# A change to a kernel

A Trainium2 kernel in raw Bass. Each change is traced through the code before it is run; then its result is given, and at the end why.

## The inputs

The reference program's inputs, by name, type and shape:

~~~text
x: float32 [8, 512, 256]
cond_256: float32 [8, 64]
cond_64: float32 [8, 64]
L0_cond_input_basis: float32 [64, 256]
L0_cond_mode_to_rank: float32 [64, 64]
L0_cond_output_basis: float32 [64, 256]
L0_ffn_router_w: float32 [256, 8]
L0_ffn_w1: float32 [8, 256, 512]
L0_ffn_w2: float32 [8, 512, 256]
L1_cond_q_right: float32 [4, 64]
L1_cond_spectral_gate: float32 [1, 1, 1, 64]
L1_ffn_wqkv: float32 [2, 256, 1536]
L1_ffn_q_scale: float32 [2, 64]
L1_ffn_k_scale: float32 [2, 64]
L1_ffn_wo: float32 [2, 512, 256]
L1_ffn_ln_g: float32 [2, 256]
L1_ffn_ln_b: float32 [2, 256]
L1_ffn_w1: float32 [2, 256, 1364]
L1_ffn_b1: float32 [2, 1364]
L1_ffn_w2: float32 [2, 682, 256]
L1_ffn_b2: float32 [2, 256]
~~~

## The kernel

This version passes the check below. Parts that the changes do not touch are left out, as marked.

~~~python
from contextlib import ExitStack
import concourse.bass as bass
from concourse import mybir
from concourse.alu_op_type import AluOpType as ALU
import numpy as np
F32 = mybir.dt.float32
BF16 = mybir.dt.bfloat16
U32 = mybir.dt.uint32
ACT = mybir.ActivationFunctionType
AX = mybir.AxisListType
P = 128
B, T, D = 8, 512, 256
DC = D // P
NW = T // P
K = 64
E, F = 8, 512
FC = F // P
TOP = 2
G = TOP * NW
TILES = TOP * B * T // P + E
PAIRS = TILES // 2
CH = B * NW
MW = K + E
N_MADE = 19
L = 2
H, DH = 8, 64
INNER = H * DH
IC = INNER // P
HID = D * 4 * 2 // 3
HJ = [P] * ((HID - P // 2) // P) + [(HID - P // 2) % P, P // 2]
NJ = len(HJ)
AT = [sum(HJ[:j]) for j in range(NJ)]
FULL = NJ - 2
GATE_AT = [HID + HJ[-1] + AT[j] for j in range(NJ - 1)] + [HID]
MASKED = -1.0e30
LN_EPS = 1e-5
NORM_FLOOR = 1e-24
LN_SHIFT = 2.0 ** 20
class Counter:
    def __init__(self, start=None):
        self.n = dict(start or {})
    def take(self, name, k):
        v = self.n.get(name, 0)
        self.n[name] = v + k
        return v
def window_start(s, l, w):
    return [dict(kind=kind, s=s, l=l, w=w) for kind in ("qkv", "rope", "square_sum", "norm", "turn")]
ORDERS = [line.split() for line in """
# ... lines 49 to 52 left out
""".strip().split("\n")]
def attention_steps(s, l, after, before=None):
    out = []
    for w in range(NW):
        following = window_start(s, l, w + 1) if w + 1 < NW else window_start(*after, 0) if after else []
        following = {x["kind"]: x for x in following}
        for name in ORDERS[w]:
# ... lines 60 to 65 left out
            if name.endswith("'"):
                at_ = (s, l, w - 1) if w else before and (*before, NW - 1)
            if at_:
                out.append(dict(kind=kind, s=at_[0], l=at_[1], w=at_[2], **(dict(g=int(g)) if g else {})))
    if after is None:
        for name in ORDERS[0]:
            if name.endswith("'"):
# ... lines 73 to 75 left out
def ffn_steps(s, l):
    def st(kind, **kw):
        return dict(kind=kind, s=s, l=l, **kw)
    out = [st("wo", c=c) for c in range(DC)] + [st("mean"), st("var"), st("hnorm")]
    out += [st("gate", j=j) for j in range(NJ)] + [st("gelu")]
    out += [st("value", j=j) for j in range(NJ - 1)] + [st("down", c=c) for c in range(DC)]
    return out
def load_steps(s):
    return [dict(kind="load", s=s), dict(kind="rotate", s=s)]
def pick_steps(s):
    return [dict(kind="pick", s=s, k=k) for k in range(TOP)]
def out_steps(s):
    return [dict(kind="out", s=s)]
FFN_AT = [4, 8, 12, 17, 17, 20, 20, 23, 26, 26, 28, 28, 33, 33, 33, 33, 35, 41, 49]
TAIL_AT = [18, 47, 60]
LOAD_AT = [8, 17, 26, 40]
VECTOR_LATER = dict(down=-2, fin=-3, hnorm=-2, mean=-2, out=-3, rr=1, score=-1, square_sum=-1, turn_p=-1, value=-1, var=-3, wo=-1)
SCALAR_LATER = dict(gate=1, gelu=6, load=1, mean=2, qkv=3, score=4, turn=1, var=3)
def own_order(steps, later):
    at = sorted(range(len(steps)), key=lambda n: (n + later.get(steps[n]["kind"], 0), n))
    return [steps[n] for n in at]
def place(attention, other, where):
    out, j = [], 0
    upto = before_next(attention)
    for i, x in enumerate(attention):
        while j < len(other) and min(where[j], upto) <= i:
            out.append(other[j])
            j += 1
        out.append(x)
    return out + other[j:]
def before_next(attention):
    found = [i for i, x in enumerate(attention) if x["kind"] == "qkv" and x["w"] == 0]
    return found[-1] if found else len(attention)
def head_of(g, hh):
    return 4 * (g // 2) + g % 2 + 2 * hh
USES = dict(qkv=3, turn=2, turn_r=1, wo=1, mean=1, var=1, gate=1, value=1, down=1, load=DC, rotate=DC, out=NW)
# ... lines 112 to 141 left out
    def section(att, after, before, other, where):
        return place(attention_steps(*att, after, before), other, where)
# ... lines 144 to 148 left out
    def front(picks):
        return (section((1, 0), (0, 1), (0, 0), ffn_steps(0, 0), ffn_at)
                + section((0, 1), (1, 1), (1, 0), picks + ffn_steps(1, 0), [0] * len(picks) + ffn_at))
# ... lines 152 to 161 left out
def build(nc, x, cond_256, cond_64, L0_cond_input_basis, L0_cond_mode_to_rank, L0_cond_output_basis,
# ... lines 163 to 166 left out
    NP = 3
    USE, WIN, GRP, FFN, OUTS = per["use"], per["win_qkv"], per["grp_pv"], per["ffn"], per["outs"]
    LOADS = per["load"]
    assert per["pick"] == LOADS
    assert USE % NP == 0 and WIN % 4 == 0 and GRP % 4 == 0
    ITER = B // 2
    hid_d = nc.dram_tensor("hid_rows", [P * CH, K], F32, kind="Internal").ap()
    w1p_d = nc.dram_tensor("w1_folded", [E * K, F], F32, kind="Internal").ap()
    slots_y = nc.dram_tensor("slots_y", [TILES * P, D], F32, kind="Internal").ap()
    SY = slots_y.rearrange("(u a p) d -> u p a d", p=P, a=2)
    x1 = nc.dram_tensor("x_after_moe", [B, P, NW, D], F32, kind="Internal").ap()
    with ExitStack() as whole:
        def scope(stack):
            return (lambda name, shape, dt=F32: stack.enter_context(nc.sbuf_tensor(name, shape, dt)),
                    lambda name, shape, dt=F32: stack.enter_context(nc.psum_tensor(name, shape, dt)),
                    lambda name: stack.enter_context(nc.semaphore(name)))
        sb, _, sem = scope(whole)
        ident = sb("ident", [P, P])
        mean_w = sb("mean_w", [P, P])
        ident_bf = sb("ident_bf", [P, P], BF16)
# ... lines 187 to 205 left out
        loaded = sem("loaded")
        small_b = sem("small_b")
        XROW = x.rearrange("b (w p) d -> b p w d", p=P)
        experts = ExitStack()
        sb_e = lambda name, shape, dt=F32: experts.enter_context(nc.sbuf_tensor(name, shape, dt))
        w1m = sb_e("w1m", [P, E, DC, F])
        w2m = sb_e("w2m", [P, E, FC, D])
        tile_w1 = sb_e("tile_w1", [1, TILES], U32)
        idx = sb_e("idx", [P, TILES], U32)
        tile_expert = sb_e("tile_expert", [1, TILES], U32)
        with ExitStack() as st:
            sb, ps, sem = scope(st)
            rw = sb("rw", [P, DC, E])
            basis = sb("basis", [K, D])
            basisT = sb("basisT", [P, DC, K])
            raw = sb("raw", [K, K])
            rawT = sb("rawT", [K, K])
            outb = sb("outb", [K, D])
            outbT = sb("outbT", [P, DC, K])
            c256 = sb("c256", [P, B])
            c64 = sb("c64", [K, B])
            aug = sb("aug", [K, 2 * K])
            row = sb("row", [K, 2 * K])
            below = sb("below", [K, K])
            small = sb("small", [K, 16])
            UT = sb("UT", [K, K])
            mtrT = sb("mtrT", [K, K])
            prod = sb("prod", [K, K])
            srow = sb("srow", [K, 1])
            cs = sb("cs", [K, B])
            base = sb("base", [K, MW])
            qr = sb("qr", [P, 4])
            nql = sb("nql", [P, 4])
            nqr = sb("nqr", [P, 4])
            ql = sb("ql", [P, 4])
            gate = sb("gate", [P, 1])
            ss = sb("ss", [P, 8])
            sq8 = sb("sq8", [P, 2, B])
            Lm = sb("Lm", [P, 4, 4])
            Rm = sb("Rm", [P, 4, 4])
            coef = sb("coef", [P, 4, 4])
            cterm = sb("cterm", [P, 4, 4])
            rtab = sb("rtab", [P, 4, NW, DH])
            sc = sb("sc", [P, L, 4, DH])
# ... lines 250 to 262 left out
            earlier = sb("earlier", [P, P], BF16)
# ... lines 264 to 267 left out
            sizes = [2 * B // 2 * MW, B // 2 * MW], [CH * E, CH * E] + [CH] * 6 + [B * G] * 3 + [TILES]
            starts = [[sum(of[:k]) for k in range(len(of))] for of in sizes]
            parts = [[late[i][:, a:a + n_] for a, n_ in zip(starts[i], sizes[i])] for i in range(2)]
            Z = parts[0][0][0:K, :].rearrange("p (a j n) -> p a j n", a=2, n=MW)
            M = parts[0][1].rearrange("p (j n) -> p j n", n=MW)
# ... lines 273 to 300 left out
            pb = ps("pb", [P, 512])
            rk = ps("rk", [P, 512])
            lnb_b = xb[:, 0, :]
            turn_bank = [tb, [xb[:, 2, :], xb[:, 3, :]]]
            proj_bank = [pb, xb[:, 1, :]]
            tok_bank = [xb[:, b, :] for b in range(4)] + [tb[0], tb[1], pb, rk]
            basis_in = sem("basis_in")
            small_in = sem("small_in")
            small_late = sem("small_late")
            made = sem("made")
            pe_prep = sem("pe_prep")
            v_prep = sem("v_prep")
            p_prep = sem("p_prep")
            a_prep = sem("a_prep")
            x_in = [sem(f"x_in{i}") for i in range(3)]
            x_full = sem("x_full")
            x_copied = sem("x_copied")
            proj_full = sem("proj_full_r")
            projT_done = sem("projT_done")
            w1p_full = sem("w1p_full")
            w1p_copied = sem("w1p_copied")
            w1p_stored = [sem(f"w1p_stored{i}") for i in range(4)]
            lnb_full = sem("lnb_full")
            UT_full = sem("UT_full")
            UT_copied = sem("UT_copied")
            mtr_full = sem("mtr_full")
            mtr_copied = sem("mtr_copied")
            z_ready = sem("z_ready")
            m_full = sem("m_full")
            m_ready = sem("m_ready")
            tok_full = sem("tok_full")
            lg_taken = sem("lg_taken")
            hid_taken = sem("hid_taken")
            hid_stored = sem("hid_stored")
            hits_ready = sem("hits_ready")
            gap_done = sem("gap_done")
            exp_done = sem("exp_done_a")
            totals_full = sem("totals_full")
            totals_ready = sem("totals_ready")
            count_full = sem("count_full")
            spread_ready = sem("spread_ready")
            rank_full = sem("rank_full")
            hot_ready = sem("hot_ready")
            hot_used = sem("hot_used")
            chunk_copied = sem("chunk_copied")
            N_SMALL = 8
            N_LATE = 16
            PREP_QN = 5
            N_POOL = 28
            ROUND = 1.5 * 2.0 ** 23
            with nc.Block() as block:
                @block.sync
                def _(sp):
                    n = [0, 0]
                    def small_load(dst, src, what=small_in):
                        sp.dma_start(dst, src, allow_slow_non_contiguous=True).then_inc(what, 16)
                        n[what is small_late] += 1
                    def load_x(b):
                        sp.dma_start(xin[b % 3][:, :, :], XROW[b]).then_inc(x_in[b % 3], 16)
                    sp.dma_start(raw[:, :], L0_cond_mode_to_rank).then_inc(basis_in, 16)
                    sp.dma_start(basis[:, :], L0_cond_input_basis).then_inc(basis_in, 16)
                    sp.dma_start(outb[:, :], L0_cond_output_basis).then_inc(basis_in, 16)
                    for b in range(3):
                        load_x(b)
                    for half in range(2):
                        small_load(c256[half * K:(half + 1) * K, :], cond_256.rearrange("b k -> k b"))
                        small_load(qr[half * K:(half + 1) * K, :], L1_cond_q_right.rearrange("q k -> k q"))
                        small_load(gate[half * K:(half + 1) * K, :],
                                   L1_cond_spectral_gate.rearrange("a b c k -> k (a b c)"))
                    small_load(c64[:, :], cond_64.rearrange("b k -> k b"))
                    small_load(rw[:, :, :], L0_ffn_router_w.rearrange("(c p) e -> p c e", p=P))
                    def load_w1(e):
                        sp.dma_start(w1m[:, e, :, :], L0_ffn_w1[e].rearrange("(c p) f -> p c f", p=P)
                                     ).then_inc(expert_w1, 16)
# ... lines 375 to 391 left out
                    small_load(b2[:, :, :], L1_ffn_b2.rearrange("l (c p) -> p l c", p=P), small_late)
                    assert n == [N_SMALL, N_LATE], n
                    for e in range(E):
                        sp.dma_start(w2m[:, e, :, :], L0_ffn_w2[e].rearrange("(c p) d -> p c d", p=P)
                                     ).then_inc(expert_w2, 16)
                    for l in range(L):
                        src = L1_ffn_w1[l].rearrange("(c p) n -> p c n", p=P)
                        for to, at_, n_ in ((0, 0, HID), (HID, HID + AT[-1], HJ[-1]), (HID + HJ[-1], HID, AT[-1])):
                            sp.dma_start(w1[:, l, :, to:to + n_], src[:, :, at_:at_ + n_]).then_inc(layer_weights, 16)
                    for l in range(L):
                        sp.dma_start(wqkv[:, l, :, :], L1_ffn_wqkv[l].rearrange("(c p) n -> p c n", p=P)
# ... lines 403 to 417 left out
                def _(pool):
                    pool.memset(ident[:, :], 0.0).then_inc(made, 1)
                    pool.memset(ones[:, :], 1.0).then_inc(made, 1)
                    pool.memset(below[:, :], 0.0).then_inc(made, 1)
                    pool.memset(mask[:, :, :], 0.0).then_inc(made, 1)
                    pool.memset(earlier[:, :], 1.0).then_inc(made, 1)
# ... lines 424 to 446 left out
                    def pool_step(ins):
                        n[0] += 1
                        ins.then_inc(p_prep, 1)
                        pool.wait_ge(p_prep, n[0])
# ... lines 451 to 463 left out
                    QN = n[0]
# ... lines 465 to 473 left out
                    W_, X_, Y_, Z_ = 0, 1, 2, 3
# ... lines 475 to 509 left out
                    pool_step(pool.tensor_copy(offset[:, :], off_i[:, :]))
                    assert n[0] == N_POOL, n[0]
                    pool.wait_ge(small_late, 16 * N_LATE)
                    for l in range(L):
                        for kind in range(4):
                            last = pool.tensor_tensor(tabs[:, l, kind, :, :], rtab[:, kind, :, :],
                                                   sc[:, l, kind, :].unsqueeze(1).to_broadcast([P, NW, DH]), ALU.mult)
                @block.tensor
                def _(pe):
# ... lines 519 to 521 left out
                    def done(mm):
                        n[0] += 1
                        mm.then_inc(pe_prep, 1)
                    done(pe.matmul(rk[0:K, 0:K], raw[:, :], raw[:, :], start=True, stop=True))
                    done(pe.transpose(pb[0:K, 0:K], raw[:, :], ident[0:K, 0:K]))
                    for c in range(DC):
                        pe.transpose(tb[0][:, c * K:(c + 1) * K], outb[:, c * P:(c + 1) * P], ident[0:K, 0:K])
                    for c in range(DC):
                        mm = pe.transpose(tb[1][:, c * K:(c + 1) * K], basis[:, c * P:(c + 1) * P], ident[0:K, 0:K])
                    done(mm)
                    assert n[0] == 3
                    def turn_x(b, c):
                        pe.wait_ge(x_in[b % 3], 16 * (b // 3) + 16)
                        if b >= 2:
                            pe.wait_ge(x_copied, DC * (b - 2) + c + 1)
                        for w in range(NW):
                            mm = pe.transpose(turn_bank[b % 2][c][:, w * P:(w + 1) * P],
                                              xin[b % 3][:, w, c * P:(c + 1) * P], ident[:, :])
                        mm.then_inc(x_full, 1)
                    def proj(b, c):
                        if c == 0:
                            pe.wait_ge(x_copied, DC * b + DC)
                            if b >= 2:
                                pe.wait_ge(projT_done, b - 1)
                        half = slice(b % 2 * K, b % 2 * K + K)
                        mm = pe.matmul(proj_bank[b % 2][half, :], basisT[:, c, :], xT[b % 2][:, c, :],
                                       start=(c == 0), stop=(c == DC - 1))
                        if c == DC - 1:
                            mm.then_inc(proj_full, 1)
                    def fold(e, c):
                        if c == 0:
                            pe.wait_ge(expert_w1, 16 * E)
                            pe.wait_ge(projT_done, B)
                            if e >= 2:
                                pe.wait_ge(w1p_copied, e - 1)
                        mm = pe.matmul(proj_bank[e % 2][0:K, :], outbT[:, c, :], w1m[:, e, c, :],
                                       start=(c == 0), stop=(c == DC - 1))
                        if c == DC - 1:
                            mm.then_inc(w1p_full, 1)
                    def router_product():
                        for c in range(DC):
                            mm = pe.matmul(lnb_b[0:K, K:K + E], outbT[:, c, :], rw[:, c, :],
                                           start=(c == 0), stop=(c == DC - 1))
                        mm.then_inc(lnb_full, 1)
                    beside = [(turn_x, 0, 0), (turn_x, 0, 1)]
                    for b in range(B):
                        if b + 1 < B:
                            beside += [(turn_x, b + 1, 0), (turn_x, b + 1, 1)]
                        beside += [(proj, b, 0), (proj, b, 1)]
                    beside += [(fold, e, c) for e in range(E) for c in range(DC)]
                    for k in range(K):
                        pe.wait_ge(v_prep, 3 + 3 * k)
                        pe.matmul(rk[0:K, k:K + k + 1], ident[0:K, k:k + 1].to_broadcast([K, K]), aug[:, k:K + k + 1],
                                  start=True, stop=True).then_inc(pe_prep, 1)
                        if k >= 4 and beside:
                            do, which, c = beside.pop(0)
                            do(which, c)
                    assert not beside
                    pe.wait_ge(small_in, 16 * N_SMALL)
                    router_product()
                    base_v = 3 + 3 * K
                    pe.wait_ge(v_prep, base_v)
                    pe.transpose(rk[0:K, 0:K], aug[:, K:2 * K], ident[0:K, 0:K]).then_inc(UT_full, 1)
                    pe.wait_ge(UT_copied, 1)
                    pe.wait_ge(w1p_copied, E)
                    pe.matmul(pb[0:K, 0:K], UT[:, :], rawT[:, :], start=True, stop=True).then_inc(mtr_full, 1)
                    pe.wait_ge(z_ready, 1)
                    for par in range(2):
                        mm = pe.matmul(xb[par * K:(par + 1) * K, 0, 0:B // 2 * MW], mtrT[:, :],
                                       Z[:, par, :, :].rearrange("p j n -> p (j n)"), start=True, stop=True)
                    mm.then_inc(m_full, 1)
                    pe.wait_ge(m_ready, 1)
                    for j in range(B // 2):
                        for w in range(NW):
                            for par in range(2):
                                half = slice(par * K, par * K + K)
                                mm = pe.matmul(tok_bank[2 * j + par][:, w * MW:(w + 1) * MW],
                                               projT[half, j, w * P:(w + 1) * P], M[half, j, :], start=True, stop=True)
                                if w == NW - 1:
                                    mm.then_inc(tok_full, 1)
                    all_hits = hits[:, :, :, :, :].rearrange("p b k w e -> p (b k w) e")
                    pe.wait_ge(hits_ready, 1)
                    pe.wait_ge(hid_taken, 3)
                    for e in range(E):
                        mm = pe.matmul(xb[0:K, 1, e:e + 1], all_hits[:, :, e], ones_bf[:, 0:1], start=True, stop=True)
                    mm.then_inc(totals_full, 1)
                    ranks = xb[:, 0, :]
                    pe.matmul(ranks, earlier[:, :], all_hits.rearrange("p g e -> p (g e)"), start=True, stop=False)
                    pe.wait_ge(totals_ready, 1)
                    pe.matmul(xb[:, 1, 2 * E:3 * E], ones_bf[0:K, :], totals[:, :], start=True, stop=True
                              ).then_inc(count_full, 1)
                    pe.wait_ge(spread_ready, 1)
                    pe.matmul(ranks, ones_bf[0:K, :], spread[:, :, :].rearrange("p g e -> p (g e)"),
                              start=False, stop=True).then_inc(rank_full, 1)
                    for b in range(B):
                        pe.wait_ge(hot_ready, b + 1)
                        for g in range(G):
                            mm = pe.matmul(xb[:, 2, 0:2 * TILES], hot_row[b % 2][:, :, g],
                                           hot_id[b % 2][:, :, :, g].rearrange("p a t -> p (a t)"),
                                           start=(b == 0 and g == 0), stop=(b == B - 1 and g == G - 1))
                        mm.then_inc(hot_used, 1)
                @block.vector
                def _(v):
                    n = [0]
                    def step(ins):
                        n[0] += 1
                        ins.then_inc(v_prep, 1)
                        v.wait_ge(v_prep, n[0])
                    v.wait_ge(made, N_MADE)
                    v.wait_ge(pe_prep, 3)
                    v.tensor_copy(rawT[:, :], pb[0:K, 0:K])
                    v.tensor_copy(basisT[:, :, :], tb[1][:, 0:DC * K].rearrange("p (c k) -> p c k", c=DC))
                    v.tensor_copy(outbT[:, :, :], tb[0][:, 0:DC * K].rearrange("p (c k) -> p c k", c=DC))
                    v.tensor_copy(aug[:, K:2 * K], ident[0:K, 0:K])
                    step(v.tensor_scalar(prod[:, :], ident[0:K, 0:K], 1e-4, None, ALU.mult))
                    step(v.tensor_tensor(aug[:, 0:K], rk[0:K, 0:K], prod[:, :], ALU.add))
                    v.tensor_copy(base[:, 0:K], ident[0:K, 0:K])
                    step(v.memset(small[:, :], 0.0))
                    for k in range(K):
                        step(v.tensor_scalar(small[:, 1:2], aug[:, k:k + 1], below[:, k:k + 1], None, ALU.mult))
                        live = slice(k, K + k + 1)
                        v.wait_ge(pe_prep, 3 + k + 1)
                        v.reciprocal(small[:, 0:1], rk[0:K, k:k + 1])
                        step(v.tensor_scalar(row[:, live], rk[0:K, live], small[:, 1:2], None, ALU.mult))
                        step(v.scalar_tensor_tensor(aug[:, live], row[:, live], small[:, 0:1], aug[:, live],
                                                    ALU.mult, ALU.add))
                    step(v.tensor_tensor(row[:, 0:K], aug[:, 0:K], ident[0:K, 0:K], ALU.mult))
                    step(v.tensor_reduce(small[:, 2:3], row[:, 0:K], AX.X, ALU.add))
                    v.wait_ge(UT_full, 1)
                    v.tensor_copy(UT[:, :], rk[0:K, 0:K]).then_inc(UT_copied, 1)
                    v.wait_ge(lnb_full, 1)
                    v.tensor_copy(base[:, K:MW], lnb_b[0:K, K:K + E])
                    v.wait_ge(a_prep, 4)
                    step(v.tensor_scalar(small[:, 5:6], small[:, 4:5], small[:, 4:5], small[:, 2:3],
                                         ALU.mult, ALU.mult))
                    step(v.tensor_scalar(small[:, 6:7], small[:, 5:6], -0.5, 1.5, ALU.mult, ALU.add))
                    v.wait_ge(mtr_full, 1)
                    step(v.tensor_tensor(prod[:, :], pb[0:K, 0:K], rawT[:, :], ALU.mult))
                    v.tensor_copy(mtrT[:, :], pb[0:K, 0:K])
                    step(v.tensor_reduce(small[:, 9:10], prod[:, :], AX.X, ALU.add))
                    step(v.tensor_scalar(small[:, 7:8], small[:, 9:10], 0.0, 2.0, ALU.is_ge, ALU.mult))
                    step(v.tensor_scalar(small[:, 8:9], small[:, 7:8], -1.0, small[:, 6:7], ALU.add, ALU.mult))
                    step(v.tensor_scalar(srow[:, :], small[:, 8:9], small[:, 4:5], None, ALU.mult))
                    step(v.tensor_scalar(cs[:, :], c64[:, :], srow[:, 0:1], None, ALU.mult))
                    for par in range(2):
                        last = v.tensor_tensor(Z[:, par, :, :],
                                               base[:, :].unsqueeze(1).to_broadcast([K, B // 2, MW]),
                                               cs[:, par:B:2].unsqueeze(2).to_broadcast([K, B // 2, MW]), ALU.mult)
                    last.then_inc(z_ready, 1)
                    v.wait_ge(m_full, 1)
                    for par in range(2):
                        half = slice(par * K, par * K + K)
                        last = v.tensor_tensor(M[half, :, :],
                                               xb[half, 0, 0:B // 2 * MW].rearrange("p (j n) -> p j n", j=B // 2),
                                               c256[half, par:B:2].unsqueeze(2).to_broadcast([K, B // 2, MW]), ALU.mult)
                    last.then_inc(m_ready, 1)
                    for b in range(B):
# ... lines 679 to 685 left out
                    def best(of, k, biggest):
                        step(v.tensor_reduce(biggest[:, :], of[:, :, :], AX.X, ALU.max))
                        step(v.tensor_tensor(top[:, :, :], of[:, :, :], biggest[:, :].unsqueeze(2).to_broadcast(by_chunk),
                                             ALU.is_equal))
                        step(v.tensor_tensor(top[:, :, :], top[:, :, :], rev[:, :].unsqueeze(1).to_broadcast(by_chunk),
                                             ALU.mult))
                        step(v.tensor_reduce(first_of[:, :], top[:, :, :], AX.X, ALU.max))
                        return v.tensor_tensor(
                            hits[:, :, k, :, :], top[:, :, :].rearrange("p (b w) e -> p b w e", b=B),
                            first_of[:, :].rearrange("p (b w) -> p b w", b=B).unsqueeze(3).to_broadcast([P, B, NW, E]),
                            ALU.is_equal)
                    step(best(lg, 0, m1))
# ... lines 698 to 700 left out
                    best(lg, 1, m2).then_inc(hits_ready, 1)
                    v.tensor_tensor(gap[:, :], m2[:, :], m1[:, :], ALU.subtract).then_inc(gap_done, 1)
                    v.wait_ge(totals_full, 1)
                    v.tensor_copy(totals[:, :], xb[0:K, 1, 0:E]).then_inc(totals_ready, 1)
                    v.wait_ge(totals_ready, 1)
                    v.tensor_tensor(spread[:, :, :], earlier[0:K, 0:K].unsqueeze(2).to_broadcast([K, K, E]),
                                    totals[:, :].unsqueeze(1).to_broadcast([K, K, E]), ALU.mult).then_inc(spread_ready, 1)
                    v.wait_ge(count_full, 1)
                    step(v.tensor_copy(count[:, :], xb[:, 1, 2 * E:3 * E]))
                    step(v.tensor_tensor(over[:, :, :], count[:, :].unsqueeze(2).to_broadcast([P, E, CH]),
                                         limit[:, :].unsqueeze(1).to_broadcast([P, E, CH]), ALU.is_gt))
                    step(v.tensor_reduce(tiles[:, :], over[:, :, :], AX.X, ALU.add))
                    step(v.tensor_tensor(behind[:, :, :], below_e[:, :, :],
                                         tiles[:, :].unsqueeze(1).to_broadcast([P, E, E]), ALU.mult))
# ... lines 715 to 729 left out
                    for b in range(B):
# ... lines 731 to 736 left out
                        step(v.tensor_tensor(hot_tile[:, :, :], iota_r[:, 0:TILES, :],
                                             tile_bf[:, b, :].unsqueeze(1).to_broadcast([P, TILES, 8]), ALU.is_equal))
                        v.tensor_scalar(hot_id[b % 2][:, 0, :, :], hot_tile[:, :, :], part[:, 0:1], None, ALU.mult)
                        v.tensor_tensor(
                            hot_id[b % 2][:, 1, :, :], hot_tile[:, :, :],
                            chunk[:, b, :, :].rearrange("p k w -> p (k w)").unsqueeze(1).to_broadcast([P, TILES, 8]),
                            ALU.mult).then_inc(hot_ready, 1)
                    tt_ = [1, TILES, E]
                    step(v.tensor_tensor(tile_a[:, :, :], offset[0:1, :].unsqueeze(2).to_broadcast(tt_),
                                         begin[0:1, :].unsqueeze(1).to_broadcast(tt_), ALU.is_ge))
                    step(v.tensor_reduce(tile_f[:, :], tile_a[:, :, :], AX.X, ALU.add))
                    v.tensor_scalar(tile_expert[:, :], tile_f[:, :], -1.0, None, ALU.add)
                    v.tensor_scalar(tile_w1[:, :], tile_f[:, :], -1.0, float(K), ALU.add, ALU.mult)
                    v.wait_ge(chunk_copied, 1)
# ... lines 751 to 753 left out
                    step(v.tensor_scalar(den[:, :], eg[:, :], 1.0, 2.0, ALU.add, ALU.mult))
                    step(v.reciprocal(den[:, :], den[:, :]))
                    wk = wts[:, :, :].rearrange("p b (k w) -> p b k w", k=TOP)
                    dn = den[:, :].rearrange("p (b w) -> p b w", b=B)
# ... lines 758 to 760 left out
                def _(a):
                    for l in range(L):
                        for side in range(2):
                            f = side * HID
                            a.dma_start(b1raw[:, l, side, 0:FULL],
                                        L1_ffn_b1[l, f:f + FULL * P].rearrange("(j p) -> p j", p=P),
                                        allow_slow_non_contiguous=True).then_inc(small_b, 16)
                            for j in range(FULL, NJ):
                                a.dma_start(b1raw[0:HJ[j], l, side, j:j + 1],
                                            L1_ffn_b1[l, f + AT[j]:f + AT[j] + HJ[j]].rearrange("(p o) -> p o", o=1),
                                            allow_slow_non_contiguous=True).then_inc(small_b, 16)
                    a.preload_act_table_set("natural_log_exp_and_others")
                    def copy_x(b, c):
                        a.wait_ge(x_full, b * DC + c + 1)
                        if b >= 2:
                            a.wait_ge(proj_full, b - 1)
                        a.copy(xT[b % 2][:, c, :], turn_bank[b % 2][c][:, :]).then_inc(x_copied, 1)
                    def copy_proj(b):
                        half = slice(b % 2 * K, b % 2 * K + K)
                        a.wait_ge(proj_full, b + 1)
                        a.copy(projT[half, b // 2, :], proj_bank[b % 2][half, :]).then_inc(projT_done, 1)
                    for c in range(DC):
                        copy_x(0, c)
                    for b in range(B):
                        if b + 1 < B:
                            for c in range(DC):
                                copy_x(b + 1, c)
                        copy_proj(b)
                        if b == 2:
                            a.wait_ge(p_prep, PREP_QN)
                            a.activation(ss[:, 2:4], ss[:, 0:2], ACT.Ln).then_inc(a_prep, 1)
                            a.wait_ge(a_prep, 1)
                            a.activation(ss[:, 2:4], ss[:, 2:4], ACT.Exp, scale=-0.5).then_inc(a_prep, 1)
                    for e in range(E):
                        a.wait_ge(w1p_full, e + 1)
                        if e >= 4:
                            a.wait_ge(w1p_stored[e % 4], 16 * (e // 4))
                        a.copy(w1p[e % 4], proj_bank[e % 2][0:K, :]).then_inc(w1p_copied, 1)
                        a.wait_ge(w1p_copied, e + 1)
                        a.dma_start(w1p_d[e * K:(e + 1) * K, :], w1p[e % 4]).then_inc(w1p_stored[e % 4], 16)
                    base_v = 3 + 3 * K
                    a.wait_ge(v_prep, base_v + 2)
                    a.activation(small[:, 3:4], small[:, 2:3], ACT.Ln).then_inc(a_prep, 1)
                    a.wait_ge(a_prep, 3)
                    a.activation(small[:, 4:5], small[:, 3:4], ACT.Exp, scale=-0.5).then_inc(a_prep, 1)
                    for b in range(B):
                        a.wait_ge(lg_taken, b + 1)
                        a.copy(hidtok[:, b * NW:(b + 1) * NW, :],
                               tok_bank[b][:, 0:NW * MW].rearrange("p (w n) -> p w n", w=NW)[:, :, 0:K]
                               ).then_inc(hid_taken, 1)
                    a.wait_ge(gap_done, 1)
                    a.activation(eg[:, :], gap[:, :], ACT.Exp).then_inc(exp_done, 1)
                    a.wait_ge(hot_used, B)
                    a.copy(chunk_sum[:, :], xb[:, 2, TILES:2 * TILES]).then_inc(chunk_copied, 1)
        with ExitStack() as st:
            sb, ps, sem = scope(st)
            NB = 6
            hx = [sb(f"hx{i}", [P, 2, K]) for i in range(NB)]
            w1x = [sb(f"w1x{i}", [P, F]) for i in range(NB)]
            xs = [sb(f"xs{i}", [P, P]) for i in range(2)]
            tanh = [sb(f"tanh{i}", [P, FC, P]) for i in range(2)]
            hT = [sb(f"hT{i}", [P, 2, FC, P]) for i in range(2)]
            yt = [sb(f"yt{i}", [P, 2, D]) for i in range(NB)]
# ... lines 824 to 837 left out
            def wait_done(eng, s, value):
                if not (isinstance(value, int) and value <= 0):
                    eng.wait_ge(s, value)
            def pairs_walk(eng, one):
                with eng.Fori(0, PAIRS // NB - 1) as i:
                    for k in range(NB):
                        one(i * NB + k, k, i, PAIRS)
                for k in range(NB):
                    one(PAIRS - NB + k, k, PAIRS // NB - 1, NB - k)
            with nc.Block() as block:
                @block.sync
                def _(sp):
                    def fetch(u, k):
                        for par in range(2):
                            row_ = sp.value_load(tile_w1[0:1, bass.ds(u * 2 + par, 1)], min_val=0, max_val=(E - 1) * K)
                            sp.dma_start(w1x[k][par * K:(par + 1) * K, :], w1p_d[bass.ds(row_, K), :]).then_inc(w1_in[k], 16)
# ... lines 854 to 856 left out
                    def one(u, k, i, left):
                        sp.wait_ge(y_copied, u * 2 + 3)
                        sp.dma_start(SY[u], yt[k][:, :, :]).then_inc(y_stored[k], 16)
                        if left > NB:
                            fetch(u + NB, k)
# ... lines 862 to 865 left out
                def _(pool):
                    for u in range(PAIRS):
                        if u >= NB:
                            pool.wait_ge(x_full, u - NB + 1)
                        for par in range(2):
                            t = 2 * u + par
                            pool.indirect_dma_start(
                                out=hx[u % NB][:, par, :], out_offset=None, in_=hid_d,
                                in_offset=bass.IndirectOffsetOnAxis(ap=idx[:, t:t + 1], axis=0)
                            ).then_inc(pair_in[u % NB], 16)
                @block.tensor
                def _(pe):
                    def turn_x(u, k, n):
                        pe.wait_ge(pair_in[k], n * 32 + 32)
                        wait_done(pe, xs_done, u)
                        pe.transpose(xb[:, :], hx[k][:, :, :].rearrange("p a r -> p (a r)"), ident[:, :]).then_inc(x_full, 1)
                    def up(u, k, n):
                        pe.wait_ge(w1_in[k % NB], n * 32 + 32)
                        pe.wait_ge(xs_done, u + 1)
                        for j in range(FC):
                            for par in range(2):
                                half = slice(par * K, par * K + K)
                                mm = pe.matmul(ub[k % 2][par][:, j, :], w1x[k % NB][half, j * P:(j + 1) * P],
                                               xs[k % 2][half, :], start=True, stop=True)
                        mm.then_inc(u_full, 1)
                    def down(u, k):
                        for par in range(2):
                            e = pe.value_load(tile_expert[0:1, bass.ds(u * 2 + par, 1)], min_val=0, max_val=E - 1)
                            pe.wait_ge(h_done, u * 2 + (par + 1))
                            if par == 0:
                                pe.wait_ge(y_copied, u * 2 + 1)
                            for j in range(FC):
                                mm = pe.matmul(yb[par][:, 0:D], hT[k % 2][:, par, j, :],
                                               w2m[:, bass.ds(e, 1), j, :].rearrange("p o d -> p (o d)"),
                                               start=(j == 0), stop=(j == FC - 1))
                            mm.then_inc(y_full, 1)
                    def one(u, k, i, left):
                        if left > 2:
                            turn_x(u + 2, (k + 2) % NB, i + (k + 2) // NB)
                        if left > 1:
                            up(u + 1, k + 1, i + (k + 1) // NB)
                        down(u, k)
# ... lines 908 to 917 left out
                    def silu(u, k):
                        for par in range(2):
                            v.wait_ge(tanh_done, u * 2 + (par + 1))
                            v.scalar_tensor_tensor(hT[k % 2][:, par, :, :], tanh[par][:, :, :], 1.0, ub[k % 2][par][:, :, :],
                                                   ALU.add, ALU.mult).then_inc(h_done, 1)
                    def one(u, k, i, left):
                        if left > 1:
                            silu(u + 1, k + 1)
                        v.wait_ge(y_full, u * 2 + 2)
                        v.wait_ge(y_stored[k], i * 16 + 16)
                        v.tensor_copy(yt[k][:, 1, :], yb[1][:, 0:D]).then_inc(y_copied, 1)
# ... lines 929 to 933 left out
                    def copy_x(u, k):
                        a.wait_ge(x_full, u + 1)
                        a.copy(xs[k % 2][:, :], xb[:, :]).then_inc(xs_done, 1)
                    def act(u, k):
                        a.wait_ge(u_full, u + 1)
                        for par in range(2):
                            wait_done(a, h_done, u * 2 + (par - 1))
                            a.activation(tanh[par][:, :, :], ub[k % 2][par][:, :, :], ACT.Tanh, scale=0.5
                                         ).then_inc(tanh_done, 1)
                    def one(u, k, i, left):
                        if left > 2:
                            copy_x(u + 2, k + 2)
                        if left > 1:
                            act(u + 1, k + 1)
                        a.wait_ge(y_full, u * 2 + 1)
                        a.wait_ge(y_stored[k], i * 16 + 16)
                        a.copy(yt[k][:, 0, :], yb[0][:, 0:D]).then_inc(y_copied, 1)
# ... lines 951 to 955 left out
        with ExitStack() as st:
# ... lines 957 to 1032 left out
            def at(count, i, per_body, mul=1, add=0):
                return i * (per_body * mul) + (count * mul + add)
            def wait(eng, s, value):
                if not (isinstance(value, int) and value <= 0):
                    eng.wait_ge(s, value)
            def wait_taken(eng, u, i):
                eng.wait_ge(proj_taken[u % NP], at(u // NP, i, USE // NP, 1, 1))
            def wait_full(eng, u, i):
                eng.wait_ge(proj_full, at(u, i, USE, 1, 1))
                return pj[u % NP]
            def xs(s, c, t0=0, n=T):
                return xT[s][:, c, 1 - c + t0:1 - c + t0 + n]
            def walk(eng, one, later):
                for st in own_order(first, later):
                    one(st, 0)
                with eng.Fori(0, ITER - 1) as i:
                    for st in own_order(body, later):
                        one(st, i)
                for st in own_order(last, later):
                    one(st, ITER - 1)
            def move_p(eng, copy, st, i):
                g = st["grp"]
                n = 2 if st["w"] else 1
                eng.wait_ge(pt_full, at(g, i, GRP, 1, 1))
                wait(eng, pv_done, at(g, i, GRP, 1, -3))
                copy(pT[:, g % 4, :, 0:n, :], pt[g % 2][:, :, 0:n, :]).then_inc(pt_taken[g % 2], 1)
            with nc.Block() as block:
                @block.sync
                def _(sp):
                    def fetch(n):
                        sp.dma_start(x1tok[:, :, :], XROW[n]).then_inc(loaded, 16)
                    def fetch_again(n):
                        sp.dma_start(x1out[:, :, :], x1[n]).then_inc(reloaded, 16)
# ... lines 1066 to 1094 left out
                def _(pe):
# ... lines 1096 to 1105 left out
                    def bank(u, i):
                        wait(pe, proj_taken[u % NP], at(u // NP, i, USE // NP))
                        return pj[u % NP]
                    def one(st, i):
# ... lines 1110 to 1203 left out
                        elif kind == "mean":
                            pe.wait_ge(xsum_ready, at(st["ffn"], i, FFN, 1, 1))
                            o = bank(u, i)
                            pe.matmul(o[:, :], mean_w[:, :], xsq[:, 0, :], start=True, stop=True).then_inc(proj_full, 1)
                        elif kind == "var":
                            pe.wait_ge(var_in, at(st["ffn"], i, FFN, 1, 1))
                            o = bank(u, i)
                            pe.matmul(o[:, :], mean_w[:, :], xsq[:, 0, :], start=True, stop=True).then_inc(proj_full, 1)
                        elif kind in ("gate", "value"):
                            j = st["j"]
# ... lines 1214 to 1353 left out
                def _(v):
# ... lines 1355 to 1362 left out
                    def one(st, i):
# ... lines 1364 to 1392 left out
                        elif kind == "square_sum":
# ... lines 1394 to 1399 left out
                            v.wait_ge(summed, at(win, i, WIN, 1, 1))
                            v.tensor_scalar(ss[:, :], ss[:, :], NORM_FLOOR, None, ALU.max).then_inc(floored, 1)
                        elif kind == "norm":
                            win = st["win"]
                            v.wait_ge(added, at(win, i, WIN, 1, 1))
                            v.wait_ge(norm_ready, at(win, i, WIN, 1, 1))
                            v.tensor_tensor(
                                roped[:, :, :].rearrange("p k (h d) -> p (k h) d", h=H),
                                direct[:, :, :].rearrange("p k (h d) -> p (k h) d", h=H),
                                rn[:, :].unsqueeze(2).to_broadcast([P, 2 * H, DH]), ALU.mult).then_inc(rope_done, 1)
                        elif kind == "score":
                            n = 2 * P if w else P
# ... lines 1412 to 1424 left out
                        elif kind == "rr":
                            win = st["win"]
                            wait(v, o_ready, at(win, i, WIN))
                            v.wait_ge(exp_done, at(win, i, WIN, 4, 4))
                            v.reciprocal(rr[:, :], rs[:, win % 2, :]).then_inc(inverted, 1)
                            v.wait_ge(inverted, at(win, i, WIN, 2, 1))
                            v.tensor_copy(rr_wide[:, :, :], rr[:, :].unsqueeze(2).to_broadcast([P, H, DH])
# ... lines 1432 to 1495 left out
_INS = ["x", "cond_256", "cond_64", "L0_cond_input_basis", "L0_cond_mode_to_rank", "L0_cond_output_basis",
# ... lines 1497 to 1499 left out
def kernel(**inputs):
# ... lines 1501 to 1506 left out
    for name in _INS + ["rotary"]:
        a = rotary_tables() if name == "rotary" else _np.ascontiguousarray(inputs[name])
        arrays[f"in_{name}_dram"] = a
        args.append(nc.dram_tensor(f"in_{name}_dram", a.shape, _mybir.dt.from_np(a.dtype), kind="ExternalInput").ap())
    args.append(nc.dram_tensor("out_0_dram", (B, T, D), F32, kind="ExternalOutput").ap())
# ... lines 1512 to 1515 left out
~~~

## The check

Each version is built for the chip and then run in the instruction-level simulator with its race detector on. The run must end, and the outputs must be finite and agree with the reference within bounds. A version can fail by a data race, a semaphore race, a deadlock, NaN or inf, wrong values, a read of memory that it has not written, or a refusal by the build. The simulator fills memory that was never written with NaN and refuses most reads of bytes that still belong to an earlier tile. The race detector takes semaphore waits and drains, with what follows from them, as order. Queue order serves between TensorE's matmuls and transposes, except in the row-tile case below; on another engine it does not order a compute instruction's write after an earlier compute instruction's read, whatever the distance. It also counts as data races, when nothing orders them, two engines on one PSUM bank and 32-partition quadrant, reads included; two matmuls from different row tiles of one tiling mode into one bank and quadrant; and two Pool instructions in which different Q7 cores both read or both write the same 16 partitions, the cores being counted from each operand's start partition. A wait on an engine's compute instruction covers its earlier compute instructions. Most reads of SBUF or PSUM bytes last written under another tensor's name are refused, padding included.

## Change 1, to the kernel above

~~~diff
--- before.py
+++ after.py
@@ -13,6 +13,7 @@
 DC = D // P
 NW = T // P
 K = 64
+Q = 32
 E, F = 8, 512
 FC = F // P
 TOP = 2
@@ -224,8 +225,16 @@
             outbT = sb("outbT", [P, DC, K])
             c256 = sb("c256", [P, B])
             c64 = sb("c64", [K, B])
-            aug = sb("aug", [K, 2 * K])
-            row = sb("row", [K, 2 * K])
+            aug = sb("aug", [K, K])
+            elim = sb("elim", [K, 2, Q])
+            diag = sb("diag", [K, Q])
+            across = [sb(f"across{i}", [K, Q]) for i in range(2)]
+            factor = [sb(f"factor{i}", [K, 2]) for i in range(2)]
+            EQ = sb("EQ", [Q, Q])
+            GQ = sb("GQ", [Q, Q])
+            HQ = sb("HQ", [Q, Q])
+            EHQ = sb("EHQ", [K, Q])
+            row = sb("row", [K, Q])
             below = sb("below", [K, K])
             small = sb("small", [K, 16])
             UT = sb("UT", [K, K])
@@ -321,7 +330,7 @@
             w1p_copied = sem("w1p_copied")
             w1p_stored = [sem(f"w1p_stored{i}") for i in range(4)]
             lnb_full = sem("lnb_full")
-            UT_full = sem("UT_full")
+            quad_full = sem("quad_full")
             UT_copied = sem("UT_copied")
             mtr_full = sem("mtr_full")
             mtr_copied = sem("mtr_copied")
@@ -346,6 +355,10 @@
             N_SMALL = 8
             N_LATE = 16
             PREP_QN = 5
+            PER = 5 * Q - 2
+            AT_1 = 5 + PER
+            AT_2 = AT_1 + 5
+            AT_3 = AT_2 + 3 + PER
             N_POOL = 28
             ROUND = 1.5 * 2.0 ** 23
             with nc.Block() as block:
@@ -569,19 +582,25 @@
                             beside += [(turn_x, b + 1, 0), (turn_x, b + 1, 1)]
                         beside += [(proj, b, 0), (proj, b, 1)]
                     beside += [(fold, e, c) for e in range(E) for c in range(DC)]
-                    for k in range(K):
-                        pe.wait_ge(v_prep, 3 + 3 * k)
-                        pe.matmul(rk[0:K, k:K + k + 1], ident[0:K, k:k + 1].to_broadcast([K, K]), aug[:, k:K + k + 1],
-                                  start=True, stop=True).then_inc(pe_prep, 1)
-                        if k >= 4 and beside:
+                    def run_beside(n_):
+                        for _ in range(n_):
                             do, which, c = beside.pop(0)
                             do(which, c)
-                    assert not beside
+                    lo, hi = slice(0, Q), slice(Q, K)
+                    pe.wait_ge(v_prep, 3)
+                    run_beside(20)
+                    pe.wait_ge(v_prep, AT_1)
+                    pe.matmul(rk[lo, K:K + Q], elim[lo, 1, :], aug[lo, hi], start=True, stop=True).then_inc(quad_full, 1)
+                    run_beside(1)
+                    pe.wait_ge(v_prep, AT_2)
+                    pe.matmul(rk[hi, K + Q:K + 2 * Q], GQ[:, :], HQ[:, :], start=True, stop=True).then_inc(quad_full, 1)
+                    pe.matmul(rk[hi, K + 2 * Q:K + 3 * Q], HQ[:, :], EQ[:, :], start=True, stop=True).then_inc(quad_full, 1)
+                    run_beside(len(beside))
                     pe.wait_ge(small_in, 16 * N_SMALL)
                     router_product()
-                    base_v = 3 + 3 * K
-                    pe.wait_ge(v_prep, base_v)
-                    pe.transpose(rk[0:K, 0:K], aug[:, K:2 * K], ident[0:K, 0:K]).then_inc(UT_full, 1)
+                    pe.wait_ge(v_prep, AT_3)
+                    pe.matmul(rk[lo, K + 3 * Q:K + 4 * Q], EHQ[hi, :], elim[hi, 1, :], start=True, stop=True
+                              ).then_inc(quad_full, 1)
                     pe.wait_ge(UT_copied, 1)
                     pe.wait_ge(w1p_copied, E)
                     pe.matmul(pb[0:K, 0:K], UT[:, :], rawT[:, :], start=True, stop=True).then_inc(mtr_full, 1)
@@ -632,23 +651,55 @@
                     v.tensor_copy(rawT[:, :], pb[0:K, 0:K])
                     v.tensor_copy(basisT[:, :, :], tb[1][:, 0:DC * K].rearrange("p (c k) -> p c k", c=DC))
                     v.tensor_copy(outbT[:, :, :], tb[0][:, 0:DC * K].rearrange("p (c k) -> p c k", c=DC))
-                    v.tensor_copy(aug[:, K:2 * K], ident[0:K, 0:K])
+                    v.tensor_copy(elim[0:Q, 1, :], ident[0:Q, 0:Q])
+                    v.tensor_copy(elim[Q:K, 1, :], ident[Q:K, Q:K])
+                    v.tensor_copy(diag[0:Q, :], ident[0:Q, 0:Q])
+                    v.tensor_copy(diag[Q:K, :], ident[Q:K, Q:K])
                     step(v.tensor_scalar(prod[:, :], ident[0:K, 0:K], 1e-4, None, ALU.mult))
-                    step(v.tensor_tensor(aug[:, 0:K], rk[0:K, 0:K], prod[:, :], ALU.add))
+                    step(v.tensor_tensor(elim[0:Q, 0, :], rk[0:Q, 0:Q], prod[0:Q, 0:Q], ALU.add))
+                    step(v.tensor_tensor(aug[:, :], rk[0:K, 0:K], prod[:, :], ALU.add))
                     v.tensor_copy(base[:, 0:K], ident[0:K, 0:K])
                     step(v.memset(small[:, :], 0.0))
-                    for k in range(K):
-                        step(v.tensor_scalar(small[:, 1:2], aug[:, k:k + 1], below[:, k:k + 1], None, ALU.mult))
-                        live = slice(k, K + k + 1)
-                        v.wait_ge(pe_prep, 3 + k + 1)
-                        v.reciprocal(small[:, 0:1], rk[0:K, k:k + 1])
-                        step(v.tensor_scalar(row[:, live], rk[0:K, live], small[:, 1:2], None, ALU.mult))
-                        step(v.scalar_tensor_tensor(aug[:, live], row[:, live], small[:, 0:1], aug[:, live],
-                                                    ALU.mult, ALU.add))
-                    step(v.tensor_tensor(row[:, 0:K], aug[:, 0:K], ident[0:K, 0:K], ALU.mult))
-                    step(v.tensor_reduce(small[:, 2:3], row[:, 0:K], AX.X, ALU.add))
-                    v.wait_ge(UT_full, 1)
-                    v.tensor_copy(UT[:, :], rk[0:K, 0:K]).then_inc(UT_copied, 1)
+                    step(v.memset(UT[:, :], 0.0))
+                    def eliminate(r):
+                        for k in range(Q):
+                            to = across[k % 2]
+                            by = factor[k % 2]
+                            step(v.transpose(to[r, :], elim[r, 0, k:k + 1].to_broadcast([Q, Q])))
+                            step(v.reciprocal(small[r, 0:1], to[r, k:k + 1]))
+                            step(v.tensor_scalar(by[r, :], elim[r, :, k], small[r, 0:1], -1.0, ALU.mult, ALU.mult))
+                            if k < Q - 1:
+                                v.scalar_tensor_tensor(elim[r, 0, k + 1:Q], to[r, k + 1:Q], by[r, 0:1], elim[r, 0, k + 1:Q],
+                                                       ALU.mult, ALU.add).then_inc(v_prep, 1)
+                                v.scalar_tensor_tensor(elim[r, 1, k + 1:Q], to[r, k + 1:Q], by[r, 1:2], elim[r, 1, k + 1:Q],
+                                                       ALU.mult, ALU.add).then_inc(v_prep, 1)
+                                v.wait_ge(v_prep, n[0] + 1)
+                                n[0] += 2
+                    lo, hi = slice(0, Q), slice(Q, K)
+                    eliminate(lo)
+                    assert n[0] == AT_1, n
+                    step(v.tensor_tensor(row[lo, :], elim[lo, 0, :], diag[lo, :], ALU.mult))
+                    step(v.tensor_reduce(small[lo, 2:3], row[lo, :], AX.X, ALU.add))
+                    v.reciprocal(small[lo, 1:2], small[lo, 2:3]).then_inc(v_prep, 1)
+                    v.transpose(EQ[:, :], elim[lo, 1, :]).then_inc(v_prep, 1)
+                    n[0] += 2
+                    v.tensor_copy(UT[lo, lo], elim[lo, 1, :])
+                    v.wait_ge(quad_full, 1)
+                    v.tensor_copy(GQ[:, :], rk[lo, K:K + Q])
+                    v.wait_ge(v_prep, n[0])
+                    step(v.tensor_scalar(HQ[:, :], rk[lo, K:K + Q], small[lo, 1:2], None, ALU.mult))
+                    assert n[0] == AT_2, n
+                    v.wait_ge(quad_full, 2)
+                    step(v.tensor_tensor(elim[hi, 0, :], aug[hi, hi], rk[hi, K + Q:K + 2 * Q], ALU.subtract))
+                    v.wait_ge(quad_full, 3)
+                    step(v.tensor_scalar(EHQ[hi, :], rk[hi, K + 2 * Q:K + 3 * Q], -1.0, None, ALU.mult))
+                    eliminate(hi)
+                    step(v.tensor_copy(UT[hi, hi], elim[hi, 1, :]))
+                    assert n[0] == AT_3, n
+                    step(v.tensor_tensor(row[hi, :], elim[hi, 0, :], diag[hi, :], ALU.mult))
+                    step(v.tensor_reduce(small[hi, 2:3], row[hi, :], AX.X, ALU.add))
+                    v.wait_ge(quad_full, 4)
+                    v.tensor_copy(UT[lo, hi], rk[lo, K + 3 * Q:K + 4 * Q]).then_inc(UT_copied, 1)
                     v.wait_ge(lnb_full, 1)
                     v.tensor_copy(base[:, K:MW], lnb_b[0:K, K:K + E])
                     v.wait_ge(a_prep, 4)
@@ -798,8 +849,7 @@
                         a.copy(w1p[e % 4], proj_bank[e % 2][0:K, :]).then_inc(w1p_copied, 1)
                         a.wait_ge(w1p_copied, e + 1)
                         a.dma_start(w1p_d[e * K:(e + 1) * K, :], w1p[e % 4]).then_inc(w1p_stored[e % 4], 16)
-                    base_v = 3 + 3 * K
-                    a.wait_ge(v_prep, base_v + 2)
+                    a.wait_ge(v_prep, AT_3 + 2)
                     a.activation(small[:, 3:4], small[:, 2:3], ACT.Ln).then_inc(a_prep, 1)
                     a.wait_ge(a_prep, 3)
                     a.activation(small[:, 4:5], small[:, 3:4], ACT.Exp, scale=-0.5).then_inc(a_prep, 1)
~~~

### Trace

**Step 1. The diff, hunk by hunk.**
- `Q = 32`.
- SBUF: `aug` shrinks to [K, K]. New are `elim`, `diag`, `across[2]`, `factor[2]`, `EQ`, `GQ`, `HQ`, `EHQ`; `row` becomes [K, Q].
- Semaphore `UT_full` becomes `quad_full`.
- Constants: `PER`=158, `AT_1`=163, `AT_2`=168, `AT_3`=329.
- TensorE: the 64 pivot-row broadcasts and the final transpose go. Four 32x32 matmuls into `rk` columns 64:192 come in, and the side work runs in bulk (20, 1, rest).
- VectorE: the 64-step elimination becomes two 32-step ones, `eliminate(lo)` and `eliminate(hi)`, with block products between them.
- ScalarE: the Ln wait becomes `AT_3 + 2`.

**Step 2. Do the v_prep counts match?** Before elimination the steps are prod 1, elim 2, aug 3, small 4, UT 5. Each k gives 3 increments, plus 2 for k<31: 96+62=158, so 163 = `AT_1`. Then row 164, reduce 165, reciprocal 166, transpose 167, HQ 168 = `AT_2`. The Schur block is 169, EHQ 170, the second elimination 328, the UT[hi,hi] copy 329 = `AT_3`. The second reduce is 331, which ScalarE awaits before reading `small[:, 2:3]`, and it covers both halves. The counts agree.

**Step 3. Is the partial wait inside `eliminate` safe?** At k=0 from n=5: transpose 6, reciprocal 7, factor 8, then two updates reaching 9 and 10, with `v.wait_ge(v_prep, n[0] + 1)` at 9. The k=1 transpose reads only `elim[r, 0, 1]`, written by the update that 9 covers. Its own step waits for 11, which covers the second update before `by[r, :]` reads `elim[r, :, 1]`. `across[0]` and `factor[0]` are rewritten at k=2, after the waits of k=1 have covered their readers. At k=15 the alternate buffers serve the same way. At k=31 there is no update and every instruction is waited for. This closes.

**Step 4. Does dropping the `below` mask spoil the values?** At step k, row k has factor about -1, so its columns after k go to rounding size while its diagonal stays. Later rows see about zero from finished rows. `to` holds column k laid out as a row, which by symmetry is the pivot row for the columns used. `elim[:, 1, :]` receives column operations and ends as L^-T, the block that `UT` formerly received by transposing L^-1. The diagonal product with `diag` picks the pivots.

**Step 5. Are the block products right?** Matmul 1 gives G = L11^-1 A12. HQ is D^-1 G. Matmul 2 gives G^T D^-1 G, subtracted from `aug[hi, hi]`. Matmul 3 with EQ = L11^-1 gives A21 A11^-1, negated into EHQ. Matmul 4 gives -A11^-1 A12 L22^-T, the upper right block of L^-T. `UT[hi, lo]` is zero from the memset. The algebra holds.

**Step 6. Are the operands legal and written?** Matmuls 1 to 3 contract over partitions 0:32; matmul 4 contracts over 32:64 with both operands starting at 32. Outputs start at 0 or 32, and columns 64:192 fit the 512-column bank `rk`. The transposes are 32x32, the DVE block size by the Trainium skill's VectorE page. VectorE's SBUF pairs start in one quadrant. `diag` and `elim[:, 1]` are copied before step 1, and `aug` at 3. `GQ` is copied before the HQ step, so 168 covers it.

**Step 7. Side work.** The list has 2+14+16+16=48 entries, taken as 20, 1 and 27. The first group begins after `pe.wait_ge(v_prep, 3)`, which covers VectorE's reads of `pb` and `tb`. The single entry is `proj(4, 0)`, opening a group in `pb`; the matmuls that follow go to `rk`, another bank, so no has_written bits are lost. `turn_x`, `proj` and `fold` wait on DMAs and ScalarE, which in the printed lines wait on VectorE only after the folds. No cycle appears. Pool lines that might wait on `v_prep` or `pe_prep` are left out.

**Step 8. Row tiles in one bank.** Matmuls 1 and 4 come from row tiles 0 and 32 and both write quadrant 0 of `rk`. Could they overlap? Matmul 4 waits for `AT_3`, reached only after VectorE passed `v.wait_ge(quad_full, 3)`. That orders them.

**Step 9. VectorE reads of `rk` against TensorE writes.**
- Initial reads of `rk[0:K, ...]` end by v_prep 3; matmul 1 waits for 163. Closed.
- The GQ and HQ reads of quadrant 0 follow quad_full 1; TensorE's next write to `rk` waits for `AT_2`=168. Closed.
- After 168 TensorE issues matmul 2 into `rk[hi, 96:128]` (quad_full 2) and at once matmul 3 into `rk[hi, 128:160]` (quad_full 3), with no wait between them.
- VectorE does `v.wait_ge(quad_full, 2)` and then reads `rk[hi, K + Q:K + 2 * Q]` in the Schur subtraction.

Is matmul 3 ordered against that read? Value 2 says matmul 2 is complete and nothing about matmul 3. Matmul 3 waits on nothing VectorE does after 168. The wait for 3 stands behind the read. Both touch bank `rk`, partitions 32:64, which is one quadrant. The columns are disjoint, but the Trainium skill's PSUM page says that different addresses in one bank and quadrant still collide, and that the guard must be by bank × quadrant. The check counts that pair as a data race. Nothing closes this one.

**Step 10. The rest.** The EHQ read follows 3, and the next TensorE write to `rk` waits for `AT_3`. The read into `UT[lo, hi]` follows 4, and the later `tok_bank` write to `rk` comes after UT_copied and m_ready. Both close.

**Step 11. Weighing.** Counts, algebra and buffer rotation hold, and no deadlock is seen. The single open fault is VectorE's read of `rk[hi, 96:128]` beside the unordered matmul 3 in the same bank and quadrant. It is missing order on every schedule, and a happens-before detector needs no unlucky timing. The forecast is a data race reported as a PSUM bank conflict in the preparation block.

Verdict before the run: it fails with a data race (chance of passing: 4 in 100).

### Result

The version failed with a data race.

~~~text
PsumBankConflict: PSUM bank conflict (core 0): DVE READ(rk) and the earlier PE WRITE(rk) both use PSUM bank 7, partitions 32-63, and nothing orders them: the earlier instruction is PE instruction #66 and engine DVE is only synchronized with PE instructions through #65.
Prior Instruction I-390 :  PE Matmult out=[dt.float32@rk_set+16512:[[512, 32], [1, 32]]] in=[dt.float32@EQ_set:[[32, 32], [1, 32]], dt.float32@HQ_set:[[32, 32], [1, 32]]] start_tensor_calc=True stop_tensor_calc=True tile_size=(32, 32) tile_position=(0, 32)  update:S[quad_full]++1
Current Instruction I-917 : DVE TensorTensor wait:S[quad_full]>=2 out=[dt.float32@elim_set+2048:[[64, 32], [1, 32]]] in=[dt.float32@aug_set+2080:[[64, 32], [1, 32]], dt.float32@rk_set+16480:[[512, 32], [1, 32]]] op=AluOpType.subtract  update:S[v_prep]++1
~~~

## Trying a fix

Step 9 found it: I-390, TensorE instruction #66, is its matmul 3, and I-917 is the subtraction that waits only for `quad_full` 2, hence #65. Both use bank 7, partitions 32-63. The wait for 3 must stand before that read, which also covers `EHQ`.

~~~diff
--- before.py
+++ after.py
@@ -690,7 +690,6 @@
                     step(v.tensor_scalar(HQ[:, :], rk[lo, K:K + Q], small[lo, 1:2], None, ALU.mult))
                     assert n[0] == AT_2, n
-                    v.wait_ge(quad_full, 2)
+                    v.wait_ge(quad_full, 3)
                     step(v.tensor_tensor(elim[hi, 0, :], aug[hi, hi], rk[hi, K + Q:K + 2 * Q], ALU.subtract))
-                    v.wait_ge(quad_full, 3)
                     step(v.tensor_scalar(EHQ[hi, :], rk[hi, K + 2 * Q:K + 3 * Q], -1.0, None, ALU.mult))
                     eliminate(hi)
~~~

Waiting for 3 puts both matmuls before both VectorE reads, and the next TensorE write to `rk` waits for `AT_3`. No `v_prep` count moves, and matmul 3 waits for nothing VectorE does after 168, so no deadlock arises. What remains is a later fault that the stop hid, in the second elimination, in the numbers, or in left-out lines that might still use old counts. The recounted algebra and order make a pass likely. Chance of passing: 88 in 100.

The patched version passed the check.

The pass confirms that having matmul 3 finished before the subtraction removes the data race and that no later fault was hidden under this check; the patched version was not run on a chip. The patch cures the fault. It gives up only the overlap of the subtraction with matmul 3. Holding matmul 3 behind `pe.wait_ge(v_prep, AT_2 + 1)`, count 169, would also order the pair, so the wait for 3 did not have to move before that read.

## Why change 1 failed

The deciding rule is order by bank × quadrant, which comes from the Trainium skill's PSUM page. Before the change, each pivot matmul waited for `3 + 3 * k`, which covered VectorE's earlier reads of `rk`, and VectorE awaited that matmul before reading.

A chip is exposed too: that page reports `PSUM_COLLISION` measured for a TensorE write against a VectorE read, disjoint columns included. Whether these two short instructions would overlap in time was not run.

The trace in hindsight. Step 9 decided it, and it holds: it asked whether the wait covered every write in flight to the quadrant, not just the columns being read. The recount gives 163, 168, 170, 328, 329 and 331 for v_prep, and 48 side entries split 20, 1 and 27, with `proj(4, 0)` as the single one. Step 7 left the omitted Pool waits open; the pass shows no deadlock from them under this check.

To carry over. When several matmuls write the same PSUM bank and quadrant, check for each VectorE or ScalarE access there that every matmul issued after the awaited one is ordered after that access, is ordered before it, or goes to another bank or quadrant. If it is moved, check the other accesses to that bank and quadrant as well.
